# A change to a kernel

A Trainium2 kernel in raw Bass. Each change is traced through the code before it is run; then its result is given, and at the end why.

## The inputs

From the reference program:

~~~python
kernel_name = 'mk_adj_resnorm_d1_adj_r2_4d28b4'
_drawn_inputs = setup_inputs
def setup_inputs(seed: int=0):
    np.random.seed(seed)
    _w = jnp.asarray
    def _rec_inputs():
        import jax
        import jax.numpy as jnp
        _gk = jax.random.key(seed)
        x = -0.0002928 + 1 * jax.random.normal(jax.random.fold_in(_gk, 1), (8, 1024, 256), jnp.float32)
        _a = jax.random.bernoulli(jax.random.fold_in(_gk, 2), 0.0078125, (8, 1024, 1024))
        adj = _a
        return (x, adj)
    x, adj = _rec_inputs()
    def _L0_gnn_setup():
        import jax, jax.numpy as jnp
        import numpy as np
        QUERY_DIM = 256
        HEADS = 4
        DIM_HEAD = 64
        INNER = HEADS * DIM_HEAD
        B, N = (4, 1024)
        key = jax.random.key(seed)
        ks = jax.random.split(key, 6)
        s = 1.0 / np.sqrt(QUERY_DIM)
        x = jax.random.normal(ks[0], (B, N, QUERY_DIM), dtype=jnp.float32)
        adjacency_mask = jax.random.randint(ks[1], (B, N, N), 0, 2) > 0
        Wq = jax.random.normal(ks[2], (QUERY_DIM, INNER), dtype=jnp.float32) * s
        Wk = jax.random.normal(ks[3], (QUERY_DIM, INNER), dtype=jnp.float32) * s
        Wv = jax.random.normal(ks[4], (QUERY_DIM, INNER), dtype=jnp.float32) * s
        Wo = jax.random.normal(ks[5], (INNER, QUERY_DIM), dtype=jnp.float32) * (1.0 / np.sqrt(INNER))
        bo = jnp.zeros((QUERY_DIM,), dtype=jnp.float32)
        return {'x': x, 'adjacency_mask': adjacency_mask, 'Wq': Wq, 'Wk': Wk, 'Wv': Wv, 'Wo': Wo, 'bo': bo}
    _L0_gnn_all = _L0_gnn_setup()
    _L0_gnn_in = {k: v for k, v in _L0_gnn_all.items() if k in ('Wq', 'Wk', 'Wv', 'Wo', 'bo')}
    del _L0_gnn_all
    return {'x': x, 'adj': adj, 'L0_gnn_Wq': _L0_gnn_in['Wq'], 'L0_gnn_Wk': _L0_gnn_in['Wk'], 'L0_gnn_Wv': _L0_gnn_in['Wv'], 'L0_gnn_Wo': _L0_gnn_in['Wo'], 'L0_gnn_bo': _L0_gnn_in['bo']}
def setup_inputs(seed=0):
    import zlib
    import numpy as np
    out = dict(_drawn_inputs(seed))
    spreads = {'L0_gnn_bo': (0.0, 0.1)}
    factors = {}
    for name, (base, spread) in spreads.items():
        noise = np.random.default_rng([zlib.crc32(name.encode()), seed]).standard_normal(out[name].shape)
        drawn = base * np.exp(spread * noise) if base else spread * noise
        out[name] = jnp.asarray(drawn.astype(out[name].dtype))
    for name, factor in factors.items():
        out[name] = (out[name] * factor).astype(out[name].dtype)
    return out
~~~

## The kernel

This version passes the check below. Parts that the changes do not touch are left out, as marked.

~~~python
from contextlib import ExitStack
import concourse.bass as bass
from concourse import mybir
F32 = mybir.dt.float32
F32R = mybir.dt.float32r
BF16 = mybir.dt.bfloat16
U8 = mybir.dt.uint8
ALU = mybir.AluOpType
ACT = mybir.ActivationFunctionType
AX_X = mybir.AxisListType.X
P = 128
HALF = 512
COLUMNS = (slice(0, 64), slice(64, 128))
BIG = 2.0 ** 80
BATCHES = 8
EPS = 1e-5
def phase_order(pp, first=False, last=False):
    extra = {
        0: {0: [("prj", 0)], 1: [("prj", 1)], 2: [("v", 3), ("split", 0)], 3: [("prj", 2)], 4: [("prj", 3)], 5: [("o", 0)],
            6: [("o", 1), ("conv", 0)], 7: [("o", 2)]},
        1: {0: [("prj", 0), ("split", 1)], 1: [("o", 3), ("conv", 1)], 2: [("prj", 1)], 3: [("prj", 2), ("dev", 0), ("conv", 2)],
            4: [("prj", 3), ("dev", 1)], 5: [("v", 0), ("scale", 0)], 6: [("v", 1), ("scale", 2), ("scale", 4)],
            7: [("v", 2), ("scale", 6), ("conv", 3)]},
    }[pp]
    after = {0: {0: [("norm", 0)], 4: [("norm", 1)], 6: [("st", 0)]},
             1: {0: [("norm", 0)], 1: [("st", 1), ("st", 2)], 2: [("agg", 0)], 3: [("st", 3)], 4: [("norm", 1), ("agg", 1)]}}[pp]
# ... lines 27 to 29 left out
        after = {}
    if last and pp == 1:
        extra = {0: [("o", 3)], 2: [("dev", 0), ("dev", 1)], 4: [("scale", 0), ("scale", 2)], 5: [("scale", 4), ("scale", 6)]}
        after = {0: [("norm", 0)], 1: [("st", 1), ("st", 2)], 2: [("st", 3), ("agg", 0), ("agg", 1)], 4: [("norm", 1)]}
    blocks = []
    for n in range(8):
        order = [("mt", 0)] if first and n == 0 else []
        attention = [("att", n - 1)] if n else [("att_before", 7)]
        if last and pp == 1 and n == 7:
            order += [("s", (n, 0)), ("s", (n, 1))] + attention
        elif n % 4 == 3:
            order += [("max", (n, 0)), ("max", (n, 1))] + attention + [("s", (n, 0)), ("s", (n, 1)), ("mt", n // 4 + 1)]
        else:
            order += [("max", (n, 0)), ("s", (n, 0)), ("s", (n, 1)), ("max", (n, 1))] + attention
        order += after.get(n, [])
        if n % 4 == 1:
            order.append(("l", 0 if n > 4 else 1))
        order += extra.get(n, [])
        if n % 4 == 2:
            order.append(("newton", 0 if n > 4 else 1))
        blocks.append(order)
    return blocks
ORDERS = [phase_order(0), phase_order(1)]
FIRST_ORDER = phase_order(0, first=True)
LAST_ORDERS = [phase_order(0, last=True), phase_order(1, last=True)]
def blocks_of(b, pp):
    if b == pp == 0:
        return FIRST_ORDER
    return (LAST_ORDERS if b == BATCHES - 1 else ORDERS)[pp]
def steps_of(b, pp):
    return [step for block in blocks_of(b, pp) for step in block]
PROLOGUE = [("prj", 0), ("prj", 1), ("max", (4, 0)), ("keep", 0), ("keep", 1), ("conv", 1), ("max", (5, 0)), ("prj", 2), ("keep", 2), ("max", (6, 0)),
            ("max", (7, 0)), ("prj", 3), ("keep", 3), ("max", (4, 1)), ("max", (5, 1)), ("conv", 2), ("v", 0), ("max", (6, 1)),
            ("v", 1), ("max", (7, 1)), ("v", 2)]
FIRST_MAXIMA = [(n - 4, a) for kind, (n, a) in [step for step in PROLOGUE if step[0] == "max"]]
UNITS = ((0, 0), (1, 0), (1, 1), (0, 1))
BANKS_OF = {"s": 2, "max": 2, "prj": 1, "mt": 1, "v": 1, "o": 1, "l": 1}
class BankRing:
    def __init__(self, banks):
        self.banks, self.n, self.held = banks, 0, [None] * len(banks)
    def skip(self, kind):
        self.n += BANKS_OF.get(kind, 0)
    def take(self, kind, idx, b, pp):
        got = []
        for part in range(BANKS_OF[kind]):
            k = self.n % len(self.banks)
            got.append((self.banks[k], self.held[k]))
            self.held[k] = (kind, (*idx, part) if BANKS_OF[kind] == 2 else idx, b, pp)
            self.n += 1
        return got
def masked_attention_residual_norm(nc, xt, x, adj, adjt, wq, wk, wv, wo, bo, out):
    B, N, D = x.shape
    H = 4
    DH = D // H
    PAIRS = H // 2
    T = N // P
    KT = D // P
    SCALE = DH ** -0.5
    RING = 4
    WARM = 9
# ... lines 90 to 96 left out
    with ExitStack() as ctx:
        def sb(name, shape, dt=F32):
            return ctx.enter_context(nc.sbuf_tensor(name, shape, dt))
        def psum(name, shape):
            return ctx.enter_context(nc.psum_tensor(name, shape, F32))
        def sem(name):
            return ctx.enter_context(nc.semaphore(name))
# ... lines 104 to 116 left out
        x_parts = [sb(f"x_{part}", [P, KT, N], F32R) for part in ("hi", "lo")]
        w_parts = [[sb(f"w{n}_{part}", [P, KT, D], F32R) for part in ("hi", "lo")] for n in ("q", "k", "v")]
        adj_u8 = [sb(f"adj_u8_{i}", [P, 2, N], U8) for i in range(3)]
        mask_n = sb("mask_n", [P, T, N], BF16)
        mask_t = sb("mask_t", [P, T, N], U8)
        staged = [sb(f"staged{i}", [P, 4, N], F32R) for i in range(2)]
        hi = [[t[:, 0], t[:, 2]] for t in staged]
        lo = [[t[:, 1], t[:, 3]] for t in staged]
        plain = sb("plain", [P, 2, N])
        v_sb = sb("v_sb", [P, T, D])
        probs = [sb(f"probs{i}", [P, 2, 2, HALF]) for i in range(RING)]
        psums = sb("psums", [P, 2, 2, HALF])
        ot = sb("ot", [P, PAIRS, N])
        sums = sb("sums", [P, N])
        rsum = sb("rsum", [P, N])
        y = sb("y", [P, T, D])
        mx = sb("mx", [P, T, 2, 2])
        m = sb("m", [P, P])
        stats = sb("stats", [P, T, 6])
        mv = sb("mv", [P, T, 2])
        near = sb("near", [P, T])
        var = sb("var", [P, T])
        newton_t = sb("newton_t", [P, T])
        rstd = sb("rstd", [P, T])
        shift = sb("shift", [P, T])
        all_banks = [psum(f"ps{i}", [P, HALF]) for i in range(6)]
        ot_ps = psum("ot_ps", [P, 2, HALF])
        names = ("wq_in wk_in wv_in wo_in bias_in xt_first wq2_in wk2_in xt0_in xt1_in adj_in0 adj_in1 adj_in2 mask0_in mask1_in mask2_in mask3_in x0_in x1_in out0_st out1_st w_pool "
                 "ident_set const_set sel_set st_full pv_done max_full mt_full prj_full prj_out v_full l_full o_full "
                 "masked max_red m_done mrow_done lo_done n_done half_done l_copied r_near newton y_sum y_stat y_aggr "
                 "pair_done xh_done xl_done wh_done wl_done y_rstd y_tail tail_done y_done p_ready hi_done v_ready conv near_done sum_done xb_done")
        S = {n: sem(n) for n in names.split()}
        w_in = [S["wq_in"], S["wk_in"], S["wv_in"], S["wo_in"]]
        xt_in = [S["xt0_in"], S["xt1_in"]]
        adj_in = [S[f"adj_in{i}"] for i in range(3)]
        mask_in = [S[f"mask{c}_in"] for c in range(4)]
        x_in, out_st = [S["x0_in"], S["x1_in"]], [S["out0_st"], S["out1_st"]]
        def n_unit(s, n, a, h):
            return s * 32 + (4 * n + 2 * a + h + 1)
        def n_tile(s, n):
            return s * T + (n + 1)
        def n_max(s, i, a, h):
            if s == 0 and i < T // 2:
                return 2 * FIRST_MAXIMA.index((i, a)) + h + 1
            return s * 32 + (4 * i + 2 * a + h + 1)
        def n_half(s, f):
            return s * 2 + (f + 1)
        def n_sum(s, n):
            return s * 14 + (n // 4) * 7 + (n % 4) * 2 + 1
        def n_prj(s, k):
            return s * 4 + (k + 1)
        def n_four(b, c):
            return b * 4 + (c + 1)
        def max_of(s, n):
            return s + n // 4, (n + 4) % T
        def block_before(s, n):
            return (s, n - RING) if n >= RING else (s - 1, n - RING + T)
# ... lines 174 to 186 left out
            if kind == "l":
                return S["l_copied"], n_half(s - idx, idx)
            return S["y_sum"], n_four(b - 1, idx)
        def present(kind, idx, pp, first, last):
            if kind == "prj":
                return not last or pp == 0
            if kind == "mt":
                return not (last and pp == 1 and idx == 2)
            if kind == "max":
                return not (last and pp == 1 and idx[0] >= T // 2)
            if kind == "v":
                return not (last and pp == 1)
            if kind in ("att_before", "norm") or kind in ("l", "newton") and idx == 1:
                return not (first and pp == 0)
            if kind == "split":
                return not last
            if kind in ("o", "st", "agg", "dev", "scale"):
                return not first
            return True
        def drive(body):
            for b in range(B):
                body(b, b % 2, b == 0, b == B - 1)
        block = ctx.enter_context(nc.Block())
        @block.sync
        def _(sp):
            def load_adj(b, c):
                n = n_four(b, c) - 1
                if n >= 3:
                    sp.wait_ge(S["conv"], n - 2)
                sp.dma_start(adj_u8[n % 3][:], adj_v[b, c]).then_inc(adj_in[n % 3], 16)
            def load_mask(b, c):
                if b > 0:
                    sp.wait_ge(S["masked"], n_unit(b * 2 - 1, 4 + c, 1, 1))
                sp.dma_start(mask_t[:, 2 * c:2 * c + 2], adjt_v[b, c]).then_inc(mask_in[c], 16)
            def load_xt(b, f):
                if b == 1:
                    sp.wait_ge(S["prj_full"], n_prj(1, 2 * f + 1))
                    sp.wait_ge(S["v_full"], n_four(0, 2 * f + 1))
                elif b > 1:
                    sp.wait_ge(S["xl_done"], n_half(b - 2, f))
                fs = slice(f * HALF, (f + 1) * HALF)
                sp.dma_start(xt_sb[:, :, fs], xt_v[b][:, :, fs]).then_inc(xt_in[f], 16)
            def store(b, f):
                sp.wait_ge(S["y_done"], b * T + (T // 2) * (f + 1))
                h = slice(f * T // 2, (f + 1) * T // 2)
                sp.dma_start(out_v[b][:, h], y[:, h]).then_inc(out_st[f], 16)
            def load_x(b, f):
                if b > 0:
                    store(b - 1, f)
                    sp.wait_ge(out_st[f], b * 16)
                h = slice(f * T // 2, (f + 1) * T // 2)
                sp.dma_start(y[:, h], x_v[b][:, h]).then_inc(x_in[f], 16)
# ... lines 239 to 287 left out
        def _(pe):
            ring = BankRing(all_banks)
            def take(kind, idx, b, pp):
                banks = []
                for bank, before in ring.take(kind, idx, b, pp):
                    if before is not None:
                        pe.wait_ge(*bank_free(*before))
                    banks.append(bank)
                return banks
            def scores(s, n, a, banks):
# ... lines 298 to 301 left out
                for keys, queries in ((hi[r][1], hi[r][0]), (hi[r][1], lo[r][0]), (lo[r][1], hi[r][0])):
                    for h in range(2):
                        own = slice(h * DH, (h + 1) * DH)
                        nc.tensor.matmul(banks[h][:], keys[own, js], queries[own, fs], start=keys is hi[r][1] and queries is hi[r][0],
                                         stop=False)
                if n % 4 == 0 and a == 0:
                    pe.wait_ge(S["mrow_done"], n_half(s, f))
                for h in range(2):
                    own = slice(h * DH, (h + 1) * DH)
                    nc.tensor.matmul(banks[h][:], sel[own], mrow[own], start=False, stop=True).then_inc(S["st_full"], 1)
            def attend_tile(s, n, a):
                pp, j, f = s % 2, 2 * (n % 4) + a, n // 4
                if j == 0 and s > 0:
                    pe.wait_ge(S["n_done"], n_half(s - 1, f))
                if a == 0 and pp == 0 and f == 0:
                    pe.wait_ge(S["v_ready"], n_four(s // 2, n))
                pe.wait_ge(S["p_ready"], n_unit(s, n, a, 1))
                for h in range(2):
                    c = (pp * 2 + h) * DH
                    last = nc.tensor.matmul(ot_ps[h * DH:(h + 1) * DH, f], v_sb[:, j, c:c + DH], probs[n % RING][:, h, a],
                                            start=(j == 0), stop=(j == T - 1))
                return last
            def attend(s, n):
                attend_tile(s, n, 0)
                attend_tile(s, n, 1).then_inc(S["pv_done"], 1)
            def maxima(s, i, a, banks):
                r = s % 2
                if i == 0:
                    pe.wait_ge(S["hi_done"], n_prj(s, 1 + a))
                if i == T // 2:
                    pe.wait_ge(S["hi_done"], n_prj(s, 3))
                for h in range(2):
                    own = slice(h * DH, (h + 1) * DH)
                    nc.tensor.matmul(banks[h][:], hi[r][0][own, i * P:(i + 1) * P], hi[r][1][own, a * HALF:(a + 1) * HALF],
                                     start=True, stop=True).then_inc(S["max_full"], 1)
            def rows(s, f, bank):
                pe.wait_ge(S["m_done"], n_half(s, f) * 2)
                nc.tensor.matmul(bank[:, 0:P], m[:], ident[:], start=True, stop=True).then_inc(S["mt_full"], 1)
            def first_project(pp, k, bank, late=None):
                which, f = UNITS[k]
                for kt in range(KT):
                    if kt and late is not None:
                        pe.wait_ge(late, 16)
                    for half in COLUMNS:
                        last = nc.tensor.matmul(bank[half], w_sb[which][:, kt, pp * P + half.start:pp * P + half.stop],
                                                xt_sb[:, kt, f * HALF:(f + 1) * HALF], start=(kt == 0), stop=(kt == KT - 1))
                last.then_inc(S["prj_full"], 1)
            def project(b, pp, k, bank):
                which, f = UNITS[k]
# ... lines 351 to 354 left out
                for weights, tokens in ((wh, xh), (wl, xh), (wh, xl)):
                    if tokens is xl:
                        pe.wait_ge(S["xl_done"], n_half(b - 1, f))
                    for kt in range(KT):
                        last = nc.tensor.matmul(bank[:], weights[:, kt, pp * P:(pp + 1) * P], tokens[:, kt, f * HALF:(f + 1) * HALF],
                                                start=weights is wh and tokens is xh and kt == 0, stop=tokens is xl and kt == KT - 1)
                last.then_inc(S["prj_full"], 1)
            def values(c, bank):
                xh, xl = x_parts
                wh, wl = w_parts[2]
                terms = ((xh, wh), (xh, wl), (xl, wh))
                for t in range(2):
                    j = 2 * c + t
                    for n, (tokens, weights) in enumerate(terms):
                        for kt in range(KT):
                            last = nc.tensor.matmul(bank[:, t * D:(t + 1) * D], tokens[:, kt, j * P:(j + 1) * P], weights[:, kt, :],
                                                    start=(n == kt == 0), stop=(n == 2 and kt == KT - 1))
                last.then_inc(S["v_full"], 1)
            def first_values(c, bank):
                for t in range(2):
                    j = 2 * c + t
                    for kt in range(KT):
                        for half in COLUMNS:
                            last = nc.tensor.matmul(bank[half, t * D:(t + 1) * D], xt_sb[:, kt, j * P + half.start:j * P + half.stop],
                                                    w_sb[2][:, kt, :], start=(kt == 0), stop=(kt == KT - 1))
                last.then_inc(S["v_full"], 1)
            def row_sums(s, f, bank):
                pe.wait_ge(S["sum_done"], n_sum(s, 4 * f + 3))
                for h in range(2):
                    last = nc.tensor.matmul(bank[h * DH:(h + 1) * DH, :], ones[:], psums[:, h, f], start=True, stop=True)
                last.then_inc(S["l_full"], 1)
            def output(c, bank):
                for t in range(2):
                    i = 2 * c + t
                    for kt in range(KT):
                        for half in COLUMNS:
                            last = nc.tensor.matmul(bank[half, t * D:(t + 1) * D], ot[:, kt, i * P + half.start:i * P + half.stop],
                                                    w_sb[3][:, kt, :], start=(kt == 0), stop=(kt == KT - 1))
                last.then_inc(S["o_full"], 1)
            def body(b, par, first, last):
                for pp in range(2):
                    s = b * 2 + pp
                    for kind, idx in steps_of(b, pp):
# ... lines 398 to 406 left out
                        if kind == "o":
                            pe.wait_ge(S["n_done"], n_half(b * 2 - 1, idx // 2))
                        banks = take(kind, idx, b, pp)
                        if kind == "s":
# ... lines 411 to 444 left out
                elif kind == "v":
                    if idx == 0:
                        pe.wait_ge(S["wv_in"], 16)
                    first_values(idx, banks[0])
                else:
                    maxima(0, idx[0] - 4, idx[1], banks)
            pe.wait_ge(S["wo_in"], 16)
            pe.wait_ge(S["ident_set"], 1)
            pe.wait_ge(S["const_set"], 5)
            pe.wait_ge(S["sel_set"], 6)
            drive(body)
            end = 2 * B - 1
            pe.wait_ge(S["n_done"], n_half(end, 0))
            sums_at = [ot_ps[:, 0, 0:HALF // 2], take("l", 1, B, 0)[0][:, 0:HALF // 2]]
            def add_sums(part, start=False, stop=False):
                for c in range(2):
                    for h in range(2):
                        last = nc.tensor.matmul(sums_at[c][h * DH:(h + 1) * DH], ones[:], part[:, h, c * HALF // 2:(c + 1) * HALF // 2],
                                                start=start, stop=stop)
                    if stop:
                        last.then_inc(S["l_full"], 1)
            attend_tile(end, T - 1, 0)
            add_sums(probs[(T - 1) % RING][:, :, 0], start=True)
            pe.wait_ge(S["p_ready"], n_unit(end, T - 1, 1, 1))
            add_sums(probs[(T - 1) % RING][:, :, 1])
            bank, = take("o", 0, B, 0)
            output(0, bank)
            pe.wait_ge(S["sum_done"], n_sum(end, 5))
            add_sums(psums[:, :, 1])
            pe.wait_ge(S["pair_done"], 1)
            add_sums(psums[:, :, 0], stop=True)
            attend_tile(end, T - 1, 1).then_inc(S["pv_done"], 1)
            for c in range(1, 4):
                bank, = take("o", c, B, 0)
                if c > 1:
                    pe.wait_ge(S["half_done"], 2 * (c - 1))
                output(c, bank)
        @block.vector
        def _(dve):
            ring = BankRing(all_banks)
            def mask(s, n, a, banks):
                j, f = 2 * (n % 4) + a, n // 4
                if s % 2 == 0 and f == 0 and a == 0:
                    dve.wait_ge(mask_in[n], 16 * (s // 2 + 1))
                for h in range(2):
                    dve.wait_ge(S["st_full"], n_unit(s, n, a, h))
                    nc.vector.scalar_tensor_tensor(out=banks[h][:], in0=mask_t[:, j, f * HALF:(f + 1) * HALF], scalar=-1.0, in1=banks[h][:],
                                                   op0=ALU.add, op1=ALU.add).then_inc(S["masked"], 1)
            def sum_pair():
                both = probs[6 % RING]
                dve.wait_ge(S["l_full"], n_half(2 * B - 1, 0))
                nc.vector.tensor_tensor(out=psums[:, :, 0], in0=both[:, :, 0], in1=both[:, :, 1], op=ALU.add).then_inc(S["pair_done"], 1)
            def maxima(s, i, a, banks):
                if a == 0:
                    if i % 2 == 0:
                        dve.wait_ge(S["conv"], n_four(s // 2, i // 2))
                for h in range(2):
                    dve.wait_ge(S["max_full"], n_max(s, i, a, h))
                    nc.vector.tensor_tensor_reduce(
                        out=banks[h][:], in0=banks[h][:], in1=mask_n[:, i, a * HALF:(a + 1) * HALF], scale=1.0,
                        scalar=-3.0e38, op0=ALU.add, op1=ALU.max, accum_out=mx[:, i, h, a:a + 1]).then_inc(S["max_red"], 1)
                if i % 4 == 3 and a == 1:
                    f = i // 4
                    dve.wait_ge(S["max_red"], n_max(s, i, 1, 1))
                    if s + f > 0:
                        dve.wait_ge(S["mt_full"], n_half(s, f) - 1)
                    for at in (0, DH):
                        nc.vector.tensor_reduce(m[:, at:at + T], mx[:, 4 * f:4 * f + 4], AX_X, ALU.max).then_inc(S["m_done"], 1)
            def rows(s, f, bank):
                dve.wait_ge(S["mt_full"], n_half(s, f))
                rows = slice(0, DH + T)
                nc.vector.tensor_tensor(out=mrow[rows].rearrange("p (t q) -> p t q", q=P),
                                        in0=bank[rows, 0:P].rearrange("p (a q) -> p a q", a=1).to_broadcast([DH + T, T // 2, P]),
                                        in1=place[rows].to_broadcast([DH + T, T // 2, P]),
                                        op=ALU.mult).then_inc(S["mrow_done"], 1)
            def normalise(s, f):
                fs = slice(f * HALF, (f + 1) * HALF)
                dve.wait_ge(S["pv_done"], n_tile(s, 4 * f + 3))
                if s >= 2:
                    dve.wait_ge(S["o_full"], n_four(s // 2 - 1, 2 * f + 1))
                dve.wait_ge(S["newton"], n_half(s, f) * 3)
                nc.vector.tensor_tensor(out=ot[:, s % 2, fs], in0=ot_ps[:, f], in1=rsum[:, fs], op=ALU.mult).then_inc(S["n_done"], 1)
            def residual(b, c, bank):
                dve.wait_ge(S["xb_done"], b * 2 + c // 2 + 1)
                dve.wait_ge(S["o_full"], n_four(b, c))
                ys = y[:, 2 * c:2 * c + 2, :]
                nc.vector.tensor_tensor(out=ys, in0=bank[:].rearrange("p (t d) -> p t d", t=2), in1=ys,
                                        op=ALU.add).then_inc(S["y_sum"], 1)
            def statistics(b, c):
                dve.wait_ge(S["y_sum"], n_four(b, c))
                for t in range(2 * c, 2 * c + 2):
                    nc.vector.bn_stats(stats[:, t, :], y[:, t, :]).then_inc(S["y_stat"], 1)
            def aggregate(b, tiles):
                dve.wait_ge(S["y_stat"], b * T + tiles.stop)
                for t in range(T)[tiles]:
                    nc.vector.bn_aggr(mv[:, t, :], stats[:, t, :]).then_inc(S["y_aggr"], 1)
            def finish(tiles, count):
                def link(n):
                    dve.wait_ge(S["y_tail"], count * 4 + n)
                v, r, t = var[:, tiles], near[:, tiles], newton_t[:, tiles]
                nc.vector.tensor_scalar(v, mv[:, tiles, 1], EPS, None, ALU.add).then_inc(S["y_tail"], 1)
                dve.wait_ge(S["near_done"], 4 * B + 2 * count)
                nc.vector.tensor_tensor(out=t, in0=r, in1=r, op=ALU.mult).then_inc(S["y_tail"], 1)
                link(2)
                nc.vector.scalar_tensor_tensor(out=t, in0=t, scalar=-0.5, in1=v, op0=ALU.mult, op1=ALU.mult).then_inc(S["y_tail"], 1)
                link(3)
                nc.vector.scalar_tensor_tensor(out=rstd[:, tiles], in0=t, scalar=1.5, in1=r, op0=ALU.add, op1=ALU.mult).then_inc(S["y_tail"], 1)
                link(4)
            def scale(tiles):
                for t in range(T)[tiles]:
                    nc.vector.tensor_scalar(y[:, t, :], y[:, t, :], mv[:, t, 0:1], rstd[:, t:t + 1],
                                            ALU.subtract, ALU.mult).then_inc(S["tail_done"], 1)
            def body(b, par, first, last):
                for pp in range(2):
                    s = b * 2 + pp
                    for kind, idx in steps_of(b, pp):
# ... lines 561 to 579 left out
                        elif kind == "agg":
                            aggregate(b - 1, slice(idx * T // 2, (idx + 1) * T // 2))
            dve.wait_ge(S["ident_set"], 1)
            dve.wait_ge(S["const_set"], 5)
            by_head = [ident[:, 0:T].rearrange("p (t h) -> p t h", h=2), ident[:, DH:DH + T].rearrange("p (t h) -> p t h", h=2)]
            nc.vector.tensor_tensor(out=sel_t[:], in0=by_head[0][:, :, 0], in1=by_head[1][:, :, 1], op=ALU.add).then_inc(S["sel_set"], 1)
            nc.vector.tensor_tensor(out=place_t[:], in0=by_head[0], in1=by_head[1], op=ALU.add).then_inc(S["sel_set"], 1)
            dve.wait_ge(S["sel_set"], 2)
            nc.vector.tensor_reduce(sel_col[:], sel_t[:], AX_X, ALU.add).then_inc(S["sel_set"], 1)
            nc.vector.tensor_reduce(place[:], place_t[:], AX_X, ALU.add).then_inc(S["sel_set"], 1)
            dve.wait_ge(S["sel_set"], 4)
            nc.vector.tensor_copy(sel[:], sel_col[:].to_broadcast([P, P])).then_inc(S["sel_set"], 1)
            nc.vector.tensor_scalar(place[:], place[:], -1.0, None, ALU.mult).then_inc(S["sel_set"], 1)
            dve.wait_ge(S["sel_set"], 6)
            for kind, idx in PROLOGUE:
                if kind not in BANKS_OF:
                    continue
                banks = [bank for bank, _ in ring.take(kind, idx, -1, 1)]
                if kind == "max":
                    maxima(0, idx[0] - 4, idx[1], banks)
            drive(body)
            ring.take("l", 1, B, 0)
            out_banks = [ring.take("o", c, B, 0)[0][0] for c in range(4)]
            residual(B - 1, 0, out_banks[0])
            statistics(B - 1, 0)
            quarters = [slice(HALF, HALF + HALF // 2), slice(HALF + HALF // 2, N)]
            dve.wait_ge(S["l_full"], n_half(2 * B - 1, 1))
            nc.vector.reciprocal(rsum[:, quarters[0]], ot_ps[:, 0, 0:HALF // 2]).then_inc(S["half_done"], 1)
            dve.wait_ge(S["half_done"], 1)
            dve.wait_ge(S["pv_done"], n_tile(2 * B - 1, T - 1))
            dve.wait_ge(S["o_full"], n_four(B - 2, 3))
            nc.vector.tensor_tensor(out=ot[:, 1, quarters[0]], in0=ot_ps[:, 1, 0:HALF // 2], in1=rsum[:, quarters[0]],
                                    op=ALU.mult).then_inc(S["half_done"], 1)
            residual(B - 1, 1, out_banks[1])
            dve.wait_ge(S["newton"], 4 * B * 3)
            nc.vector.tensor_tensor(out=ot[:, 1, quarters[1]], in0=ot_ps[:, 1, HALF // 2:HALF], in1=rsum[:, quarters[1]],
                                    op=ALU.mult).then_inc(S["half_done"], 2)
            for c in range(1, 4):
                if c > 1:
                    residual(B - 1, c, out_banks[c])
                statistics(B - 1, c)
                aggregate(B - 1, slice(0, 4) if c == 1 else slice(2 * c, 2 * c + 2))
            for c in range(2):
                tiles = slice(T // 2 + 2 * c, T // 2 + 2 * c + 2)
                finish(tiles, c)
                scale(tiles)
        @block.scalar
        def _(act):
            ring = BankRing(all_banks)
            def convert(b, c):
                n = n_four(b, c) - 1
                act.wait_ge(adj_in[n % 3], 16 * (n // 3 + 1))
                if b > 0:
                    act.wait_ge(S["max_red"], n_max(b * 2 - 1, 2 * c + 1, 1, 1))
                nc.scalar.activation(mask_n[:, 2 * c:2 * c + 2, :], adj_u8[n % 3][:], ACT.Copy, bias=-1.0, scale=1.0).then_inc(S["conv"], 1)
            def exp(s, n, a, banks):
                if a == 0 and s * T + n >= RING:
                    before = block_before(s, n)
                    act.wait_ge(S["pv_done"], n_tile(*before))
                    act.wait_ge(S["sum_done"], n_sum(*before))
                for h in range(2):
                    act.wait_ge(S["masked"], n_unit(s, n, a, h))
                    nc.scalar.activation(probs[n % RING][:, h, a], banks[h][:], ACT.Exp, scale=SCALE * BIG).then_inc(S["p_ready"], 1)
            def split_tokens(b, f):
                fs = slice(f * HALF, (f + 1) * HALF)
                act.wait_ge(xt_in[f], 16 * b + 16)
                if b > 1:
                    act.wait_ge(S["prj_full"], n_prj(b * 2 - 1, 2 * f + 1))
                    act.wait_ge(S["v_full"], n_four(b - 1, 2 * f + 1))
                nc.scalar.copy(x_parts[0][:, :, fs], xt_sb[:, :, fs]).then_inc(S["xh_done"], 1)
            def split_weights():
                for n, late in enumerate(("wq2_in", "wk2_in", "wv_in")):
                    act.wait_ge(S[late], 16)
                    nc.scalar.copy(w_parts[n][0][:], w_sb[n][:]).then_inc(S["wh_done"], 1)
            def complement(count, queries):
                act.wait_ge(S["newton"], count * 3 - 2)
                nc.scalar.activation(sums[:, queries], sums[:, queries], ACT.Identity, bias=two[:, 0:1], scale=-1.0).then_inc(S["newton"], 1)
            def near_reciprocal(count, queries):
                nc.scalar.activation(rsum[:, queries], sums[:, queries], ACT.Ln).then_inc(S["r_near"], 1)
                act.wait_ge(S["r_near"], count * 2 - 1)
                nc.scalar.activation(rsum[:, queries], rsum[:, queries], ACT.Exp, scale=-1.0).then_inc(S["r_near"], 1)
            def high_part(s, k, bank):
                which, f = UNITS[k]
                act.wait_ge(S["prj_full"], n_prj(s, k))
                nc.scalar.activation(hi[s % 2][which][:, f * HALF:(f + 1) * HALF], bank[:], ACT.Copy,
                                     scale=1.0 if which else 1.0 / BIG).then_inc(S["hi_done"], 1)
            def rounded_part(s, k):
                which, f = UNITS[k]
                fs = slice(f * HALF, (f + 1) * HALF)
                act.wait_ge(S["prj_out"], n_prj(s, k))
                nc.scalar.copy(hi[s % 2][which][:, fs], plain[:, which, fs]).then_inc(S["hi_done"], 1)
            def whole_part(s, k, bank):
                which, f = UNITS[k]
                act.wait_ge(S["prj_full"], n_prj(s, k))
                if s > 0:
                    act.wait_ge(S["lo_done"], n_prj(s - 1, k))
                nc.scalar.activation(plain[:, which, f * HALF:(f + 1) * HALF], bank[:], ACT.Copy,
                                     scale=1.0 if which else 1.0 / BIG).then_inc(S["prj_out"], 1)
            def values(b, c, bank):
                act.wait_ge(S["v_full"], n_four(b, c))
                if b > 0:
                    act.wait_ge(S["pv_done"], n_tile(b * 2 - 1, 4 + c))
                nc.scalar.copy(v_sb[:, 2 * c:2 * c + 2, :], bank[:].rearrange("p (t d) -> p t d", t=2)).then_inc(S["v_ready"], 1)
            def row_sums(s, f, bank):
                fs = slice(f * HALF, (f + 1) * HALF)
                act.wait_ge(S["l_full"], n_half(s, f))
                if s > 0:
                    act.wait_ge(S["n_done"], n_half(s - 1, f))
                nc.scalar.copy(sums[:, fs], bank[:]).then_inc(S["l_copied"], 1)
                act.wait_ge(S["l_copied"], n_half(s, f))
                near_reciprocal(n_half(s, f), fs)
            def deviation(b, tiles, count):
                act.wait_ge(S["y_aggr"], b * T + tiles.stop)
                nc.scalar.activation(near[:, tiles], mv[:, tiles, 1], ACT.Ln, bias=eps[:, 0:1], scale=1.0).then_inc(S["near_done"], 1)
                act.wait_ge(S["near_done"], count * 2 - 1)
                nc.scalar.activation(near[:, tiles], near[:, tiles], ACT.Exp, scale=-0.5).then_inc(S["near_done"], 1)
            def scale(b, tiles):
                if tiles.start % 4 == 0:
                    act.wait_ge(S["y_rstd"], n_half(b, tiles.start // 4) * 7)
                for t in range(T)[tiles]:
                    nc.scalar.activation(y[:, t, :], y[:, t, :], ACT.Identity, bias=shift[:, t:t + 1],
                                         scale=rstd[:, t:t + 1]).then_inc(S["y_done"], 1)
            def body(b, par, first, last):
                for pp in range(2):
                    s = b * 2 + pp
                    for kind, idx in steps_of(b, pp):
# ... lines 706 to 712 left out
                            ring.skip(kind)
                            continue
                        banks = [bank for bank, _ in ring.take(kind, idx, b, pp)] if kind in BANKS_OF else []
                        if kind == "split_w":
                            split_weights()
                        elif kind == "split":
                            split_tokens(b + 1, idx)
                        elif kind == "newton":
                            f = idx
                            complement(n_half(s - f, f), slice(f * HALF, (f + 1) * HALF))
                        elif kind == "s":
                            exp(s, *idx, banks)
                        elif kind == "prj":
                            whole_part(s + 1, idx, banks[0])
                            rounded_part(s + 1, idx)
                        elif kind == "v":
                            values(b + pp, idx, banks[0])
                        elif kind == "l":
                            row_sums(s - idx, idx, banks[0])
                        elif kind == "dev":
                            deviation(b - 1, slice(idx * T // 2, (idx + 1) * T // 2), n_half(b - 1, idx))
                        elif kind == "scale":
                            scale(b - 1, slice(idx, idx + 2))
            for n in range(2):
                act.dma_start(w_sb[n][:, :, 0:P], w_v[n][:, :, 0:P]).then_inc(w_in[n], 16)
            nc.scalar.preload_act_table_set("natural_log_exp_and_others")
            act.wait_ge(S["const_set"], 5)
            kept = {}
            convert(0, 0)
# ... lines 742 to 744 left out
                    continue
                if kind == "keep":
                    whole_part(0, idx, kept[idx])
                    continue
                banks = [bank for bank, _ in ring.take(kind, idx, -1, 1)]
                if kind == "prj":
                    kept[idx] = banks[0]
                    high_part(0, idx, banks[0])
                elif kind == "v":
                    values(0, idx, banks[0])
            drive(body)
            quarter = slice(HALF + HALF // 2, N)
            (bank, _), = ring.take("l", 1, B, 0)
            act.wait_ge(S["l_full"], n_half(2 * B - 1, 1) + 1)
            nc.scalar.copy(sums[:, quarter], bank[:, 0:HALF // 2]).then_inc(S["l_copied"], 1)
            act.wait_ge(S["l_copied"], n_half(2 * B - 1, 1))
            near_reciprocal(n_half(2 * B - 1, 1), quarter)
            complement(4 * B, quarter)
            deviation(B - 1, slice(0, 4), 2 * B - 1)
            deviation(B - 1, slice(4, 6), 2 * B)
            scale(B - 1, slice(0, 2))
            deviation(B - 1, slice(6, 8), 2 * B + 1)
            scale(B - 1, slice(2, 4))
        @block.gpsimd
        def _(pool):
            nc.gpsimd.memset(psums[:, 0, 0, 0:P], 1.0).then_inc(S["w_pool"], 1)
            pool.wait_ge(S["w_pool"], 1)
            nc.gpsimd.affine_select(out=ident[:], in_=psums[:, 0, 0, 0:P], compare_op=ALU.is_equal, fill=0.0, base=0,
                                    pattern=[[-1, P]], channel_multiplier=1).then_inc(S["ident_set"], 1)
            nc.gpsimd.memset(eps[:], EPS).then_inc(S["const_set"], 1)
            nc.gpsimd.memset(m[:], 0.0).then_inc(S["const_set"], 1)
            nc.gpsimd.memset(two[:], 2.0).then_inc(S["const_set"], 1)
            nc.gpsimd.memset(ones[:], 1.0).then_inc(S["const_set"], 1)
            nc.gpsimd.memset(mrow[:].bitcast(F32), 0.0).then_inc(S["const_set"], 1)
            def ratio(count, queries):
                l, r = sums[:, queries], rsum[:, queries]
                pool.wait_ge(S["r_near"], count * 2)
                nc.gpsimd.tensor_tensor(out=l, in0=l, in1=r, op=ALU.mult).then_inc(S["newton"], 1)
            def exact(count, queries):
                l, r = sums[:, queries], rsum[:, queries]
                pool.wait_ge(S["newton"], count * 3 - 1)
                nc.gpsimd.tensor_tensor(out=r, in0=r, in1=l, op=ALU.mult).then_inc(S["newton"], 1)
            def low_tokens(b, f):
                fs = slice(f * HALF, (f + 1) * HALF)
                pool.wait_ge(S["xh_done"], n_half(b - 1, f))
                nc.gpsimd.tensor_tensor(out=x_parts[1][:, :, fs], in0=xt_sb[:, :, fs], in1=x_parts[0][:, :, fs].bitcast(F32),
                                        op=ALU.subtract).then_inc(S["xl_done"], 1)
            def low_weights():
                for n in range(3):
                    pool.wait_ge(S["wh_done"], n + 1)
                    nc.gpsimd.tensor_tensor(out=w_parts[n][1][:], in0=w_sb[n][:], in1=w_parts[n][0][:].bitcast(F32),
                                            op=ALU.subtract).then_inc(S["wl_done"], 1)
            def low_part(s, k):
                (which, f) = UNITS[k]
                fs = slice(f * HALF, (f + 1) * HALF)
                pool.wait_ge(S["hi_done"], n_prj(s, k))
                pool.wait_ge(S["prj_out"], n_prj(s, k))
                nc.gpsimd.tensor_tensor(out=lo[s % 2][which][:, fs], in0=plain[:, which, fs], in1=hi[s % 2][which][:, fs].bitcast(F32),
                                        op=ALU.subtract).then_inc(S["lo_done"], 1)
            def sum_tile(s, n, a):
                f, both = n // 4, probs[n % RING]
                pool.wait_ge(S["p_ready"], n_unit(s, n, a, 1))
                if n % 4 == 0:
                    if a == 0:
                        return
                    if s > 0:
                        pool.wait_ge(S["l_full"], n_half(s - 1, f))
                    nc.gpsimd.tensor_tensor(out=psums[:, :, f], in0=both[:, :, 0], in1=both[:, :, 1], op=ALU.add).then_inc(S["sum_done"], 1)
                    return
                pool.wait_ge(S["sum_done"], n_sum(s, n - 1) + a)
                nc.gpsimd.tensor_tensor(out=psums[:, :, f], in0=psums[:, :, f], in1=both[:, :, a], op=ALU.add).then_inc(S["sum_done"], 1)
            def add_bias(b, f):
                h = slice(f * T // 2, (f + 1) * T // 2)
                pool.wait_ge([S["x0_in"], S["x1_in"]][f], b * 16 + 16)
                nc.gpsimd.tensor_tensor(out=y[:, h], in0=y[:, h], in1=bias_row[:].rearrange("p (a d) -> p a d", a=1).to_broadcast([P, T // 2, D]),
                                        op=ALU.add).then_inc(S["xb_done"], 1)
            def deviation(b, f):
                h, count = slice(f * T // 2, (f + 1) * T // 2), n_half(b, f)
                def link(n):
                    pool.wait_ge(S["y_rstd"], (count - 1) * 7 + n)
# ... lines 825 to 880 left out
_OUT = ((8, 1024, 256), "float32")
def kernel(x, adj, L0_gnn_Wq, L0_gnn_Wk, L0_gnn_Wv, L0_gnn_Wo, L0_gnn_bo):
# ... lines 883 to 893 left out
    for name, a in sent.items():
        a = _np.ascontiguousarray(a)
        arrays[f"in_{name}_dram"] = a
        args.append(nc.dram_tensor(f"in_{name}_dram", a.shape, _mybir.dt.from_np(a.dtype), kind="ExternalInput").ap())
    args.append(nc.dram_tensor("out_0_dram", _OUT[0], _mybir.dt.from_np(_np.dtype(_OUT[1])), kind="ExternalOutput").ap())
# ... lines 899 to 902 left out
~~~

## The check

Each version is built for the chip and then run in the instruction-level simulator with its race detector on. The run must end, and the outputs must be finite and agree with the reference within bounds. A version can fail by a data race, a semaphore race, a deadlock, NaN or inf, wrong values, a read of memory that it has not written, or a refusal by the build. The simulator fills memory that was never written with NaN and refuses most reads of bytes that still belong to an earlier tile. The race detector takes semaphore waits and drains, with what follows from them, as order. Queue order serves between TensorE's matmuls and transposes, except in the row-tile case below; on another engine it does not order a compute instruction's write after an earlier compute instruction's read, whatever the distance. It also counts as data races, when nothing orders them, two engines on one PSUM bank and 32-partition quadrant, reads included; two matmuls from different row tiles of one tiling mode into one bank and quadrant; and two Pool instructions in which different Q7 cores both read or both write the same 16 partitions, the cores being counted from each operand's start partition. A wait on an engine's compute instruction covers its earlier compute instructions. Most reads of SBUF or PSUM bytes last written under another tensor's name are refused, padding included.

## Change 1, to the kernel above

~~~diff
--- before.py
+++ after.py
@@ -41,6 +41,8 @@
             order += [("max", (n, 0)), ("max", (n, 1))] + attention + [("s", (n, 0)), ("s", (n, 1)), ("mt", n // 4 + 1)]
         else:
             order += [("max", (n, 0)), ("s", (n, 0)), ("s", (n, 1)), ("max", (n, 1))] + attention
+        if n % 4 == 0:
+            order.append(("raw", 0 if n else 1))
         order += after.get(n, [])
         if n % 4 == 1:
             order.append(("l", 0 if n > 4 else 1))
@@ -126,6 +128,7 @@
         v_sb = sb("v_sb", [P, T, D])
         probs = [sb(f"probs{i}", [P, 2, 2, HALF]) for i in range(RING)]
         psums = sb("psums", [P, 2, 2, HALF])
+        raw = sb("raw", [P, 2, HALF])
         ot = sb("ot", [P, PAIRS, N])
         sums = sb("sums", [P, N])
         rsum = sb("rsum", [P, N])
@@ -139,10 +142,10 @@
         newton_t = sb("newton_t", [P, T])
         rstd = sb("rstd", [P, T])
         shift = sb("shift", [P, T])
-        all_banks = [psum(f"ps{i}", [P, HALF]) for i in range(6)]
-        ot_ps = psum("ot_ps", [P, 2, HALF])
+        all_banks = [psum(f"ps{i}", [P, HALF]) for i in range(7)]
+        ot_ps = psum("ot_ps", [P, HALF])
         names = ("wq_in wk_in wv_in wo_in bias_in xt_first wq2_in wk2_in xt0_in xt1_in adj_in0 adj_in1 adj_in2 mask0_in mask1_in mask2_in mask3_in x0_in x1_in out0_st out1_st w_pool "
-                 "ident_set const_set sel_set st_full pv_done max_full mt_full prj_full prj_out v_full l_full o_full "
+                 "ident_set const_set sel_set st_full pv_done ot_out max_full mt_full prj_full prj_out v_full l_full o_full "
                  "masked max_red m_done mrow_done lo_done n_done half_done l_copied r_near newton y_sum y_stat y_aggr "
                  "pair_done xh_done xl_done wh_done wl_done y_rstd y_tail tail_done y_done p_ready hi_done v_ready conv near_done sum_done xb_done")
         S = {n: sem(n) for n in names.split()}
@@ -196,7 +199,7 @@
                 return not (last and pp == 1 and idx[0] >= T // 2)
             if kind == "v":
                 return not (last and pp == 1)
-            if kind in ("att_before", "norm") or kind in ("l", "newton") and idx == 1:
+            if kind in ("att_before", "norm") or kind in ("l", "newton", "raw") and idx == 1:
                 return not (first and pp == 0)
             if kind == "split":
                 return not last
@@ -311,14 +314,14 @@
                     nc.tensor.matmul(banks[h][:], sel[own], mrow[own], start=False, stop=True).then_inc(S["st_full"], 1)
             def attend_tile(s, n, a):
                 pp, j, f = s % 2, 2 * (n % 4) + a, n // 4
-                if j == 0 and s > 0:
-                    pe.wait_ge(S["n_done"], n_half(s - 1, f))
+                if j == 0 and s + f > 0:
+                    pe.wait_ge(S["ot_out"], n_half(s, f) - 1)
                 if a == 0 and pp == 0 and f == 0:
                     pe.wait_ge(S["v_ready"], n_four(s // 2, n))
                 pe.wait_ge(S["p_ready"], n_unit(s, n, a, 1))
                 for h in range(2):
                     c = (pp * 2 + h) * DH
-                    last = nc.tensor.matmul(ot_ps[h * DH:(h + 1) * DH, f], v_sb[:, j, c:c + DH], probs[n % RING][:, h, a],
+                    last = nc.tensor.matmul(ot_ps[h * DH:(h + 1) * DH], v_sb[:, j, c:c + DH], probs[n % RING][:, h, a],
                                             start=(j == 0), stop=(j == T - 1))
                 return last
             def attend(s, n):
@@ -454,8 +457,7 @@
             pe.wait_ge(S["sel_set"], 6)
             drive(body)
             end = 2 * B - 1
-            pe.wait_ge(S["n_done"], n_half(end, 0))
-            sums_at = [ot_ps[:, 0, 0:HALF // 2], take("l", 1, B, 0)[0][:, 0:HALF // 2]]
+            sums_at = [take("l", 1, B, 0)[0][:, 0:HALF // 2] for _ in range(2)]
             def add_sums(part, start=False, stop=False):
                 for c in range(2):
                     for h in range(2):
@@ -519,11 +521,11 @@
                                         op=ALU.mult).then_inc(S["mrow_done"], 1)
             def normalise(s, f):
                 fs = slice(f * HALF, (f + 1) * HALF)
-                dve.wait_ge(S["pv_done"], n_tile(s, 4 * f + 3))
+                dve.wait_ge(S["ot_out"], n_half(s, f))
                 if s >= 2:
                     dve.wait_ge(S["o_full"], n_four(s // 2 - 1, 2 * f + 1))
                 dve.wait_ge(S["newton"], n_half(s, f) * 3)
-                nc.vector.tensor_tensor(out=ot[:, s % 2, fs], in0=ot_ps[:, f], in1=rsum[:, fs], op=ALU.mult).then_inc(S["n_done"], 1)
+                nc.vector.tensor_tensor(out=ot[:, s % 2, fs], in0=raw[:, f], in1=rsum[:, fs], op=ALU.mult).then_inc(S["n_done"], 1)
             def residual(b, c, bank):
                 dve.wait_ge(S["xb_done"], b * 2 + c // 2 + 1)
                 dve.wait_ge(S["o_full"], n_four(b, c))
@@ -598,21 +600,21 @@
                 if kind == "max":
                     maxima(0, idx[0] - 4, idx[1], banks)
             drive(body)
-            ring.take("l", 1, B, 0)
+            sums_at = [ring.take("l", 1, B, 0)[0][0] for _ in range(2)]
             out_banks = [ring.take("o", c, B, 0)[0][0] for c in range(4)]
             residual(B - 1, 0, out_banks[0])
             statistics(B - 1, 0)
             quarters = [slice(HALF, HALF + HALF // 2), slice(HALF + HALF // 2, N)]
             dve.wait_ge(S["l_full"], n_half(2 * B - 1, 1))
-            nc.vector.reciprocal(rsum[:, quarters[0]], ot_ps[:, 0, 0:HALF // 2]).then_inc(S["half_done"], 1)
+            nc.vector.reciprocal(rsum[:, quarters[0]], sums_at[0][:, 0:HALF // 2]).then_inc(S["half_done"], 1)
             dve.wait_ge(S["half_done"], 1)
             dve.wait_ge(S["pv_done"], n_tile(2 * B - 1, T - 1))
             dve.wait_ge(S["o_full"], n_four(B - 2, 3))
-            nc.vector.tensor_tensor(out=ot[:, 1, quarters[0]], in0=ot_ps[:, 1, 0:HALF // 2], in1=rsum[:, quarters[0]],
+            nc.vector.tensor_tensor(out=ot[:, 1, quarters[0]], in0=ot_ps[:, 0:HALF // 2], in1=rsum[:, quarters[0]],
                                     op=ALU.mult).then_inc(S["half_done"], 1)
             residual(B - 1, 1, out_banks[1])
             dve.wait_ge(S["newton"], 4 * B * 3)
-            nc.vector.tensor_tensor(out=ot[:, 1, quarters[1]], in0=ot_ps[:, 1, HALF // 2:HALF], in1=rsum[:, quarters[1]],
+            nc.vector.tensor_tensor(out=ot[:, 1, quarters[1]], in0=ot_ps[:, HALF // 2:HALF], in1=rsum[:, quarters[1]],
                                     op=ALU.mult).then_inc(S["half_done"], 2)
             for c in range(1, 4):
                 if c > 1:
@@ -680,6 +682,11 @@
                 if b > 0:
                     act.wait_ge(S["pv_done"], n_tile(b * 2 - 1, 4 + c))
                 nc.scalar.copy(v_sb[:, 2 * c:2 * c + 2, :], bank[:].rearrange("p (t d) -> p t d", t=2)).then_inc(S["v_ready"], 1)
+            def attention(s, f):
+                act.wait_ge(S["pv_done"], n_tile(s, 4 * f + 3))
+                if s > 0:
+                    act.wait_ge(S["n_done"], n_half(s - 1, f))
+                nc.scalar.copy(raw[:, f], ot_ps[:]).then_inc(S["ot_out"], 1)
             def row_sums(s, f, bank):
                 fs = slice(f * HALF, (f + 1) * HALF)
                 act.wait_ge(S["l_full"], n_half(s, f))
@@ -722,6 +729,8 @@
                             complement(n_half(s - f, f), slice(f * HALF, (f + 1) * HALF))
                         elif kind == "s":
                             exp(s, *idx, banks)
+                        elif kind == "raw":
+                            attention(s - idx, idx)
                         elif kind == "prj":
                             whole_part(s + 1, idx, banks[0])
                             rounded_part(s + 1, idx)
@@ -754,6 +763,7 @@
                     values(0, idx, banks[0])
             drive(body)
             quarter = slice(HALF + HALF // 2, N)
+            ring.take("l", 1, B, 0)
             (bank, _), = ring.take("l", 1, B, 0)
             act.wait_ge(S["l_full"], n_half(2 * B - 1, 1) + 1)
             nc.scalar.copy(sums[:, quarter], bank[:, 0:HALF // 2]).then_inc(S["l_copied"], 1)
~~~

### Trace

1. Hunks in order.
 - `phase_order`: a `("raw", 0 or 1)` step after attention in blocks 4 and 0.
 - New SBUF `raw` [P, 2, 512] F32, 4 KiB.
 - `all_banks` 6 to 7; `ot_ps` 2 banks to 1; new semaphore `ot_out`.
 - `present`: raw 1 is absent in the first phase.
 - `attend_tile`: the `n_done` wait becomes `ot_out`, and both halves go to one bank.
 - PE tail: `pe.wait_ge(S["n_done"], n_half(end, 0))` is removed; `sums_at` is two ring banks.
 - `normalise`: waits on `ot_out` and reads `raw[:, f]`.
 - Vector tail: reads `sums_at[0]` and the single `ot_ps`.
 - Scalar: new `attention(s, f)`, its dispatch, and one more ring take in the tail.

2. Space. PSUM is 7 + 1 = 8 banks of 2 KiB, which is the limit exactly. The printed large SBUF tensors sum to about 174 KiB with `raw`. The unprinted `xt_sb` and `w_sb` add 16 KiB by their use, and the rest is small. That is under the roughly 208 KiB usable, with more than 5 KiB spare. The copy from PSUM to SBUF by Scalar is legal, and so is the Vector product with two SBUF inputs at partition 0.

3. Does the `ot_out` count match? The order is raw(0,0)=1 in block 4 of s=0, raw(0,1)=2 in block 0 of s=1, raw(1,0)=3 and so on, so raw(s,f)=2s+f+1. `attend_tile` with j=0 waits `n_half(s, f) - 1`: s=0,f=1 waits 1; s=1,f=0 waits 2; s=15,f=1 waits 31, which is raw(15,0). Each is exactly the copy of the previous contents. `start=(j == 0)` for the next half therefore follows the copy, so there is no overwrite and no bank collision between PE and Scalar. `s + f > 0` exempts only the very first group.

4. Is `raw` overwritten early? `attention(s, f)` waits `n_done` at `n_half(s - 1, f)`, the reader of that half. For s=1,f=0 it waits 1, produced by norm 0 in block 0 of s=1. For s=1,f=1, run in block 0 of s=2, it waits 2, produced by norm 1 in block 4 of s=1. At s=0 nothing has read it. `normalise` waits `ot_out` at `n_half(s, f)`, the write of the same half. Closed both ways.

5. Can the new waits form a cycle? In block 4 Scalar waits for att 3 on PE, listed just before, and for norm 0 from block 0. PE's next attention, n=4, comes in block 5 and needs the raw step of block 4. In block 0 raw 1 waits for `att_before`, which needs only exps already issued in the previous phase. Norm 0 in block 0 needs newton 0 from block 6 of the phase before. Every printed dependence points back in the common step order, so no cycle is seen.

6. Does the seven-bank ring stay aligned? PE, Vector and Scalar each build `BankRing(all_banks)`, and both skip and take advance by `BANKS_OF`. `raw` has no entry in `BANKS_OF`, so it takes no bank. In the tail PE takes l, l, o0 to o3; Vector takes l, l, then four o; Scalar takes l twice and uses the second. All agree. The six takes are six different banks.

7. Who held the tail banks? The last eight bank parts taken in the last phase are s(6,0), s(6,1), s(7,0), s(7,1), two each; max and mt 2 are absent there, but `skip` still advances the ring past each absent max of blocks 4 to 6. With seven banks the first l takes s(6,1) part 1, the second the bank of l 0 from block 5, and o 0 takes s(5,0) part 0. `bank_free` is partly left out; a scores bank is last read by `exp`. None of these holders is a normalise product.

8. Tail sums. `add_sums` writes partitions 0:64 and 64:128 of each bank with `start=True` once and `stop=True` at the end, incrementing `l_full` after c=0 and again after c=1. Vector reads bank 0 after `n_half(2 * B - 1, 1)`, Scalar reads bank 1 after one more. The banks differ, so no collision. The Vector reads of `ot_ps` follow `dve.wait_ge(S["pv_done"], n_tile(2 * B - 1, T - 1))`. Closed.

9. What did the removed PE wait order? It guarded the reuse of half 0 of `ot_ps`, now gone. It also stood before `output(0, bank)`, which reads `ot[:, kt, 0:256]` for kt=0 and 1. `ot[:, 1, 0:512]` is written by `normalise(15, 0)`, the increment to `n_half(15, 0)` = 31. Inside `body` the same read is guarded by `if kind == "o": pe.wait_ge(S["n_done"], ...)`. The tail now has no such wait; `half_done` is waited only for c > 1, so `output(1)`, tokens 256 to 511, is bare too.

10. Does another wait cover it? Before `output(0)` PE waits bank releases (step 7), `p_ready` inside `attend_tile`, and `p_ready` at `n_unit(end, T - 1, 1, 1)`. That last one is Scalar's exp of (7,1), which waited on `masked` of (7,1), a Vector instruction. So PE knows Vector up to the mask of (7,1) and nothing later. The later waits on `sum_done` and `pair_done` come after `output(0)`.

11. Where is `normalise(15, 0)` on Vector? The norm steps give 30 calls for phases 1 to 15, so the 31st sits in the omitted part of `body`; the printed Vector tail has none. Its input `newton` at 93 needs Scalar's `complement` at the end of block 6 and then a Pool product. Before the masks of block 7 it would be covered by step 10; after them it is not. The omitted lines decide this. Placing it before the masks would hold the last exps behind the Pool product, so the later position is likelier, but not shown.

12. Do other orders lean on the removed wait? The tail writes of `rsum[:, 512:]` must follow norm 1 of phase 14, issued in block 4, before mask (7,1). Scalar's wait on `masked` covers it, and Vector's own write is behind `l_full`. Closed.

13. Weighing. Counts, banks and the `raw` handshake close. The remaining fault is PE reading `ot[:, 1, 0:512]` with no direct wait on `n_done` 31. It would be met as a data race in the tail, unless the omitted placement puts that write before the last mask. The forecast is a data race, with a real chance of a pass through that indirect order.

Verdict before the run: it fails with a data race (chance of passing: 36 in 100).

### Result

The version failed with a data race.

~~~text
RaceCondition: Single-core race (core 0)
READ(ot) without proper synchronization with prior op WRITE(ot) which is DVE instruction #1809, but this READ is only synchronized with DVE instructions through #1808.
Prior Instruction I-9103 : DVE TensorTensor wait:S[newton]>=93 out=[dt.float32@ot_set+1024:[[2048, 128], [1, 512]]] in=[dt.float32@raw_set:[[1024, 128], [1, 512]], dt.float32@rsum_set:[[1024, 128], [1, 512]]] op=AluOpType.mult  update:S[n_done]++1
Current Instruction I-6350 :  PE Matmult out=[dt.float32@ps2_set:[[512, 64], [1, 256]]] in=[dt.float32@wo_set+256:[[512, 128], [1, 256]], dt.float32@ot_set+1024:[[2048, 128], [1, 64]]] start_tensor_calc=False stop_tensor_calc=True tile_size=(128, 64) tile_position=(0, 0) 
~~~

## Trying a fix

Step 9 found this fault, and steps 10 and 11 left its placement open. The wait for 93 is `normalise(15, 0)`, whose `n_done` increment makes 31; the PE read at `ot_set+1024` is kt=1 in `output(0, bank)`. A wait for 31 must precede that read and, by queue order, `output(1)`.

~~~diff
--- before.py
+++ after.py
@@ -471,4 +471,5 @@
             add_sums(probs[(T - 1) % RING][:, :, 1])
             bank, = take("o", 0, B, 0)
+            pe.wait_ge(S["n_done"], n_half(end, 0))
             output(0, bank)
             pe.wait_ge(S["sum_done"], n_sum(end, 5))
~~~

The wait for 31 covers the Vector product, so both matmul groups on tokens 0 to 511 follow it; tokens 512 to 1023 keep `half_done`. The product needs only attention, sums and outputs issued earlier, and the passing kernel waited for it sooner, so a deadlock is unlikely. No count or space changes. The remaining risk is a second tail race hidden by the first, perhaps through left-out bank releases, but the printed handshakes close. Chance of passing: 88 in 100.

The patched version passed the check.

The pass confirms that one wait on `n_done` at 31 before `output(0, bank)` cures the fault, and that no second fault shows in the simulator; the patched version was not run on a chip. It orders a real producer before its reader and keeps the whole change. The early tail sums stay free of this wait, so only the dependent output and what PE queues behind it are held.

## Why change 1 failed

Engines run in parallel and only semaphores order them, as the Trainium skill (architecture overview) states, so a read needs a wait that reaches the write itself. Before the change, PE's tail wait stood for the reuse of `ot_ps` and covered the read of `ot` as well. A chip has no order here either: an early matmul would read the unfinished `ot`; how often that happens is not run.

The trace in hindsight. The forecast of a data race was right, by the real cause. Steps 9 and 10 decided it.

Step 9 goes beyond the printed code in one clause: `output(1)` "is bare too". `pe.wait_ge(S["pair_done"], 1)`, a Vector increment from `sum_pair`, stands before it; whether that follows `normalise(15, 0)` depends on left-out lines and is not run.

Step 11 rested on left-out lines and a guess about placement. The failing run settles it: the write lies past what PE's waits reach. Its counts hold: 15 phases times 2 norm steps is 30, and 31 * 3 is 93. Step 7 leaned on `bank_free`, partly left out; the patched version met no fault there.

To carry over. When a buffer moves and its wait is deleted, list every later access which the wait also ordered, on that engine or through it, here the matmul reads of `ot`, and check that each still follows its producer through another wait, be it on the producer's own increment or on a later instruction that covers it.
